# A change to a kernel

A Trainium2 kernel in raw Bass. Each change is traced through the code before it is run; then its result is given, and at the end why.

## The kernel

This version passes the check below.

~~~python
import concourse.bass as bass
from concourse import mybir
from contextlib import ExitStack
def flamingo_block_kernel(nc, x, x_t, ctx_t, g_xattn, g_ffn, wq_t, bq, wk_t, bk,
                          weight_t, gamma, beta, ln_weight, ln_bias_t, out):
    f32 = mybir.dt.float32
    f32r = mybir.dt.float32r
    ALU = mybir.AluOpType
    ACT = mybir.ActivationFunctionType
    AX = mybir.AxisListType
    P = 128
    B, L, N = x.shape
    C = ctx_t.shape[1]
    D = wq_t.shape[1]
    T = L // P
    KN = N // P
    KC = C // P
    EPS = 1e-5
    WHOLE = 2
    WARM = 7
    HALF = T // 2
    es = ExitStack()
    with es:
        def sb(name, shape, dt=f32):
            return es.enter_context(nc.sbuf_tensor(name, shape, dt))
        def pb(name, shape):
            return es.enter_context(nc.psum_tensor(name, shape, f32))
        def sem(name):
            return es.enter_context(nc.semaphore(name))
        wq_sb = sb("wq_sb", [P, KC, D])
        wk_sb = sb("wk_sb", [P, KC, D])
        wq_hi = sb("wq_hi", [P, KC, D], f32r)
        wq_lo = sb("wq_lo", [P, KC, D], f32r)
        wk_hi = sb("wk_hi", [P, KC, D], f32r)
        wk_lo = sb("wk_lo", [P, KC, D], f32r)
        bqk = sb("bqk", [P, 2])
        w_raw = sb("w_raw", [P, KN, N])
        w_sign = sb("w_sign", [P, KN, N], f32r)
        ln_w = sb("ln_w", [P, N])
        gain = sb("gain", [P, N])
        shift = sb("shift", [P, N])
        shift_h = sb("shift_h", [P, N])
        h_swap = sb("h_swap", [P, N])
        lnb_col = sb("lnb_col", [P, KN])
        lnb = sb("lnb", [P, KN, P], f32r)
        gates = sb("gates", [P, 2])
        tanh_g = sb("tanh_g", [P, 2])
        w_maxes = sb("w_maxes", [P, KN])
        w_max = sb("w_max", [P, 1])
        w_scale = sb("w_scale", [P, 1])
        ident = sb("ident", [P, P])
        table_in = sb("table_in", [P, T])
        neg_half = sb("neg_half", [P, T])
        ctx_sb = sb("ctx_sb", [P, B, KC, L])
        ctx_hi = sb("ctx_hi", [P, B - WHOLE, KC, L], f32r)
        ctx_lo = sb("ctx_lo", [P, B - WHOLE, KC, L], f32r)
        x_sb = sb("x_sb", [P, T, N])
        xt_raw = sb("xt_raw", [P, T, KN, P])
        xt_hi = sb("xt_hi", [P, T, KN, P], f32r)
        xt_lo = sb("xt_lo", [P, T, KN, P], f32r)
        q_hi = sb("q_hi", [P, L], f32r)
        q_lo = sb("q_lo", [P, L], f32r)
        q_hi_later = sb("q_hi_later", [P, B, L], f32r)
        q_lo_later = sb("q_lo_later", [P, B, L], f32r)
        k_hi = sb("k_hi", [P, B, L], f32r)
        k_lo = sb("k_lo", [P, B, L], f32r)
        neg_max = sb("neg_max", [P, T])
        row_sum = sb("row_sum", [P, T])
        row_inv = sb("row_inv", [P, T])
        prob = sb("prob", [P, T, L])
        pt_hi = sb("pt_hi", [P, KN, L], f32r)
        pt_lo = sb("pt_lo", [P, KN, L], f32r)
        st1 = sb("st1", [P, T, 6])
        mv1 = sb("mv1", [P, T, 2])
        unread = sb("unread", [P, 2, N])
        neg_mean1 = sb("neg_mean1", [P, T])
        sq_sum1 = sb("sq_sum1", [P, T])
        var1 = sb("var1", [P, T])
        rstd1 = sb("rstd1", [P, T])
        y_scale = sb("y_scale", [P, T])
        y_bias = sb("y_bias", [P, T])
        st2 = sb("st2", [P, T, 6])
        mv2 = sb("mv2", [P, T, 2])
        var2 = sb("var2", [P, T])
        rstd2 = sb("rstd2", [P, T])
        x1 = sb("x1", [P, T, N])
        zw = sb("zw", [P, T, N])
        zt_hi = sb("zt_hi", [P, 2, KN, P], f32r)
        zt_lo = sb("zt_lo", [P, 2, KN, P], f32r)
        ffn = sb("ffn", [P, 3, N])
        ps_score = [pb(f"ps_score{i}", [P, L]) for i in range(2)]
        ps_turn = [pb(f"ps_turn{i}", [P, L]) for i in range(2)]
        ps_y = [pb(f"ps_y{i}", [P, L]) for i in range(2)]
        ps_ffn = [pb(f"ps_ffn{i}", [P, N]) for i in range(2)]
        wq_in = sem("wq_in")
        wk_in = sem("wk_in")
        ctx_in = [[sem(f"ctx_in{b}_{k}") for k in range(KC)] for b in range(B)]
        bias_in = sem("bias_in")
        gates_in = sem("gates_in")
        w_in = [sem(f"w_in{k}") for k in range(KN)]
        rows_in = sem("rows_in")
        swap_in = sem("swap_in")
        table_done = sem("table_done")
        x_in = [sem(f"x_in{t}") for t in range(T)]
        xt_in = [sem(f"xt_in{t}") for t in range(T)]
        out_stored = [sem(f"out_stored{t}") for t in range(T)]
        ident_done = sem("ident_done")
        tanh_done = sem("tanh_done")
        sign_done = sem("sign_done")
        wmax_done = sem("wmax_done")
        scale_done = sem("scale_done")
        half_done = sem("half_done")
        lnb_done = sem("lnb_done")
        gain_done = sem("gain_done")
        shift_done = sem("shift_done")
        w_hi_done = sem("w_hi_done")
        w_lo_done = sem("w_lo_done")
        ctx_hi_done = sem("ctx_hi_done")
        ctx_lo_done = sem("ctx_lo_done")
        proj_ready = sem("proj_ready")
        proj_hi = sem("proj_hi")
        proj_lo = sem("proj_lo")
        q_moved = sem("q_moved")
        score_ready = sem("score_ready")
        pt_ready = sem("pt_ready")
        pt_hi_done = sem("pt_hi_done")
        pt_lo_done = sem("pt_lo_done")
        zt_ready = sem("zt_ready")
        zt_hi_done = sem("zt_hi_done")
        zt_lo_done = sem("zt_lo_done")
        y_ready = sem("y_ready")
        ffn_ready = sem("ffn_ready")
        ffn_evac = sem("ffn_evac")
        max_done = sem("max_done")
        exp_done = sem("exp_done")
        inv_done = sem("inv_done")
        prob_done = sem("prob_done")
        xt_hi_done = sem("xt_hi_done")
        xt_lo_done = sem("xt_lo_done")
        mean1_done = sem("mean1_done")
        square1_done = sem("square1_done")
        var1_done = sem("var1_done")
        scale1_done = sem("scale1_done")
        x_biased = sem("x_biased")
        later_zeroed = sem("later_zeroed")
        rstd1_done = sem("rstd1_done")
        ln1_done = sem("ln1_done")
        x1_done = sem("x1_done")
        stat1 = sem("stat1")
        stat2 = sem("stat2")
        rstd2_done = sem("rstd2_done")
        zw_done = sem("zw_done")
        x1b_done = sem("x1b_done")
        out_done = sem("out_done")
        last_out_done = sem("last_out_done")
        last_stored = sem("last_stored")
        STAT2 = 2 * T + 2
        block = es.enter_context(nc.Block())
        score_first = (ps_score[0], ps_score[1], ps_turn[0], ps_turn[1])
        prob_first = (ps_score[0], ps_score[1], ps_ffn[0], ps_y[1])
        prob_later = (ps_score[0], ps_score[1], ps_y[0], ps_y[1])
        proj_bank = (ps_ffn, ps_y, ps_ffn, ps_turn)
        halves = (slice(0, N // 2), slice(N // 2, N))
        half_bank = (ps_ffn[T % 2], ps_score[0])
        def prob_bank(b, t):
            return (prob_first if isinstance(b, int) else prob_later)[t]
        def score_bank(b, t):
            return score_first[t] if isinstance(b, int) else ps_score[t % 2]
        @block.sync
        def _(sp):
            def load_ctx(b):
                for k in range(KC):
                    sp.dma_start(ctx_sb[:, b, k, :], ctx_t[b, k * P:(k + 1) * P, :]).then_inc(ctx_in[b][k], 16)
            def load_xt(b, t):
                sp.dma_start(xt_raw[:, t, :, :], x_t[b, t, :, :, :]).then_inc(xt_in[t], 16)
            def load_x(b, t):
                sp.dma_start(x_sb[:, t, :], x[b, t * P:(t + 1) * P, :]).then_inc(x_in[t], 16)
            def store(b, t):
                sp.wait_ge(out_done, T * b + t + 1)
                sp.dma_start(out[b, t * P:(t + 1) * P, :], x1[:, t, :]).then_inc(out_stored[t], 16)
            for t in range(T):
                sp.sem_inc(out_stored[t], 16)
            sp.dma_start(wq_sb[:, :, :], wq_t.rearrange("(k p) d -> p k d", p=P)).then_inc(wq_in, 16)
            load_ctx(0)
            sp.dma_start(wk_sb[:, :, :], wk_t.rearrange("(k p) d -> p k d", p=P)).then_inc(wk_in, 16)
            load_ctx(1)
            for t in range(T):
                load_x(0, t)
            for b in range(2, B):
                load_ctx(b)
            for t in range(T):
                load_xt(0, t)
            for k in range(KN):
                sp.dma_start(w_raw[:, k, :], weight_t[k * P:(k + 1) * P, :]).then_inc(w_in[k], 16)
            for row, dst in ((ln_weight, ln_w), (gamma, gain), (beta, shift)):
                sp.dma_start(dst[:, :], row.rearrange("(a n) -> a n", a=1).broadcast_to([P, N]))\
                  .then_inc(rows_in, 16)
            def load_next(b, t):
                sp.wait_ge(x1_done, T * b + t + 1)
                load_x(b + 1, t)
                sp.wait_ge(xt_lo_done, T * b + t + 1)
                load_xt(b + 1, t)
            load_next(0, 0)
            sp.wait_ge(ffn_evac, 1)
            for to, frm in ((slice(0, P // 2), slice(P // 2, P)), (slice(P // 2, P), slice(0, P // 2))):
                sp.dma_start(h_swap[to, :], shift_h[frm, :]).then_inc(swap_in, 16)
            for t in range(1, T):
                load_next(0, t)
            store(0, 0)
            with sp.Fori(1, B - 1) as b:
                store(b - 1, 1)
                load_next(b, 0)
                store(b - 1, 2)
                load_next(b, 1)
                store(b - 1, T - 1)
                for t in range(2, T):
                    load_next(b, t)
                store(b, 0)
            for t in range(1, T):
                store(B - 2, t)
            for t in range(T - 2):
                store(B - 1, t)
            t = T - 1
            sp.wait_ge(last_out_done, 1)
            sp.dma_start(out[B - 1, (t - 1) * P:t * P, :], x1[:, t - 1, :]).then_inc(out_stored[t - 1], 16)
            for h, cols in enumerate(halves):
                sp.wait_ge(last_out_done, 2 + h)
                sp.dma_start(out[B - 1, t * P:(t + 1) * P, cols], x1[:, t, cols]).then_inc(last_stored, 16)
            sp.wait_ge(last_stored, 32)
            for t in range(T):
                sp.wait_ge(out_stored[t], 16 * (B + 1 if t < T - 1 else B))
        @block.tensor
        def _(pe):
            def project(b, j):
                if proj_bank[b] is ps_turn:
                    pe.wait_ge(exp_done, T)
                bank = proj_bank[b][j]
                if b < WHOLE:
                    for k in range(KC):
                        if j == 0:
                            pe.wait_ge(ctx_in[b][k], 16)
                        mm = pe.matmul(bank[:, :], (wq_sb, wk_sb)[j][:, k, :], ctx_sb[:, b, k, :],
                                       start=(k == 0), stop=(k == KC - 1))
                    mm.then_inc(proj_ready, 1)
                    return
                w_hi, w_lo = ((wq_hi, wq_lo), (wk_hi, wk_lo))[j]
                i = b - WHOLE
                pe.wait_ge(w_lo_done, 2)
                pe.wait_ge(ctx_hi_done, i + 1)
                for n, (lhs, rhs) in enumerate(((w_hi, ctx_hi), (w_lo, ctx_hi), (w_hi, ctx_lo))):
                    if n == 2:
                        pe.wait_ge(ctx_lo_done, i + 1)
                    for k in range(KC):
                        mm = pe.matmul(bank[:, :], lhs[:, k, :], rhs[:, i, k, :],
                                       start=(n == 0 and k == 0), stop=(n == 2 and k == KC - 1))
                mm.then_inc(proj_ready, 1)
            def scores(b, t):
                if isinstance(b, int):
                    if t == 0:
                        pe.wait_ge(proj_lo, 2)
                elif t == 0:
                    pe.wait_ge(q_moved, 2 * b)
                elif t >= 2:
                    pe.wait_ge(exp_done, T * b + t - 1)
                for i, (lhs, rhs) in enumerate(((q_hi, k_hi), (q_hi, k_lo), (q_lo, k_hi))):
                    mm = pe.matmul(score_bank(b, t)[:, :], lhs[:, t * P:(t + 1) * P], rhs[:, b, :],
                                   start=(i == 0), stop=(i == 2))
                mm.then_inc(score_ready, 1)
            def turn(bank, src, ready):
                for k in range(KN):
                    mm = pe.transpose(bank[:, k * P:(k + 1) * P], src[:, k * P:(k + 1) * P], ident[:, :])
                mm.then_inc(ready, 1)
            def turn_prob(b, t):
                pe.wait_ge(prob_done, T * b + t + 1)
                if isinstance(b, int):
                    if t >= 2:
                        pe.wait_ge(proj_lo, (5, 4)[t - 2])
                elif t < 2:
                    pe.wait_ge(exp_done, T * b + t + 3)
                else:
                    pe.wait_ge(x1_done, T * (b - 1) + t + 1)
                turn(prob_bank(b, t), prob[:, t, :], pt_ready)
            def turn_ffn(b, t):
                pe.wait_ge(zw_done, T * b + t + 1)
                turn(ps_turn[t % 2], zw[:, t, :], zt_ready)
            def attend(b, t):
                if t == 0:
                    pe.wait_ge(pt_hi_done, T * (b + 1))
                    if not isinstance(b, int):
                        pe.wait_ge(pt_lo_done, T * b + 3)
                pe.wait_ge(xt_lo_done, T * b + t + 1)
                if t >= 2:
                    pe.wait_ge(x1_done, T * b + t - 1)
                for i, (lhs, rhs) in enumerate(((xt_hi, pt_hi), (xt_lo, pt_hi), (xt_hi, pt_lo))):
                    if t == 0 and i == 2:
                        pe.wait_ge(pt_lo_done, T * (b + 1))
                    for k in range(KN):
                        mm = pe.matmul(ps_y[t % 2][:, :], lhs[:, t, k, :], rhs[:, k, :],
                                       start=(k == 0 and i == 0), stop=(k == KN - 1 and i == 2))
                mm.then_inc(y_ready, 1)
            def feed(b, t):
                pe.wait_ge(zt_hi_done, T * b + t + 1)
                pe.wait_ge(ffn_evac, T * b + max(t, 1))
                for i, lhs in enumerate((zt_hi, zt_lo)):
                    if i == 1:
                        pe.wait_ge(zt_lo_done, T * b + t + 1)
                    for k in range(KN):
                        mm = pe.matmul(ps_ffn[(t + 1) % 2][:, :], lhs[:, t % 2, k, :], w_sign[:, k, :],
                                       start=(k == 0 and i == 0), stop=(k == KN - 1 and i == 1))
                mm.then_inc(ffn_ready, 1)
            def back(b):
                scores(b + 1, 0)
                attend(b, 1)
                scores(b + 1, 1)
                turn_ffn(b, 0)
                attend(b, 2)
                turn_ffn(b, 1)
                scores(b + 1, 2)
                scores(b + 1, 3)
                feed(b, 0)
                attend(b, 3)
                turn_ffn(b, 2)
                turn_prob(b + 1, 0)
                turn_prob(b + 1, 1)
                turn_prob(b + 1, 2)
                feed(b, 1)
                turn_prob(b + 1, 3)
                feed(b, 2)
                turn_ffn(b, 3)
                attend(b + 1, 0)
                feed(b, 3)
            def last(b):
                attend(b, 1)
                attend(b, 2)
                turn_ffn(b, 0)
                attend(b, 3)
                turn_ffn(b, 1)
                feed(b, 0)
                turn_ffn(b, 2)
                feed(b, 1)
                turn_ffn(b, 3)
                feed(b, 2)
                t = T - 1
                pe.wait_ge(zt_lo_done, T * (b + 1))
                pe.wait_ge(ffn_evac, T * b + t)
                for h, cols in enumerate(halves):
                    for k in range(KN):
                        for i, lhs in enumerate((zt_hi, zt_lo)):
                            mm = pe.matmul(half_bank[h][:, cols], lhs[:, t % 2, k, :], w_sign[:, k, cols],
                                           start=(k == 0 and i == 0), stop=(k == KN - 1 and i == 1))
                    mm.then_inc(ffn_ready, 1)
            pe.wait_ge(later_zeroed, 2)
            for _ in range(WARM):
                pe.matmul(ps_score[0][:, :], q_hi_later[:, B - 1, :P], q_lo_later[:, B - 1, :],
                          start=True, stop=True)
            pe.wait_ge(wq_in, 16)
            project(0, 0)
            pe.wait_ge(wk_in, 16)
            project(0, 1)
            project(1, 0)
            for t in range(T):
                scores(0, t)
            project(1, 1)
            project(2, 0)
            project(2, 1)
            pe.wait_ge(ident_done, 2)
            turn_prob(0, 0)
            turn_prob(0, 1)
            project(3, 0)
            turn_prob(0, 2)
            turn_prob(0, 3)
            project(3, 1)
            attend(0, 0)
            pe.wait_ge(sign_done, 1)
            pe.wait_ge(lnb_done, 2)
            for k in range(KN):
                mm = pe.matmul(ps_ffn[0][:, :], lnb[:, k, :], w_sign[:, k, :],
                               start=(k == 0), stop=(k == KN - 1))
            mm.then_inc(ffn_ready, 1)
            with pe.Fori(0, B - 1) as b:
                back(b)
            last(B - 1)
        @block.scalar
        def _(act):
            act.wait_ge(half_done, 1)
            nc.scalar.activation(table_in[:, :], neg_half[:, :], ACT.Tanh).then_inc(table_done, 1)
            act.wait_ge(table_done, 1)
            act.dma_start(bqk[:, 0:1], bq.rearrange("(p a) -> p a", a=1)).then_inc(bias_in, 16)
            act.dma_start(bqk[:, 1:2], bk.rearrange("(p a) -> p a", a=1)).then_inc(bias_in, 16)
            act.dma_start(gates[:, 0:1], g_xattn.rearrange("(a n) -> a n", a=1).broadcast_to([P, 1]))\
               .then_inc(gates_in, 16)
            act.dma_start(gates[:, 1:2], g_ffn.rearrange("(a n) -> a n", a=1).broadcast_to([P, 1]))\
               .then_inc(gates_in, 16)
            act.dma_start(lnb_col[:, :], ln_bias_t[:, :]).then_inc(gates_in, 16)
            def round_qk(b, j):
                dst = ((q_hi[:, :] if b == 0 else q_hi_later[:, b - 1, :]), k_hi[:, b, :])[j]
                act.wait_ge(proj_ready, 2 * b + j + 1)
                nc.scalar.activation(dst, proj_bank[b][j][:, :], ACT.Identity,
                                     bias=bqk[:, j:j + 1]).then_inc(proj_hi, 1)
            def round_ctx(b):
                for k in range(KC):
                    act.wait_ge(ctx_in[b][k], 16)
                nc.scalar.activation(ctx_hi[:, b - WHOLE, :, :], ctx_sb[:, b, :, :], ACT.Copy)\
                         .then_inc(ctx_hi_done, 1)
            def exps(b, t):
                act.wait_ge(max_done, T * b + t + 1)
                nc.scalar.activation(prob[:, t, :], score_bank(b, t)[:, :], ACT.Exp,
                                     bias=neg_max[:, t:t + 1], accum_out=row_sum[:, t:t + 1])\
                         .then_inc(exp_done, 1)
            def normalise(b, t):
                act.wait_ge(inv_done, T * b + t + 1)
                nc.scalar.activation(prob[:, t, :], prob[:, t, :], ACT.Copy,
                                     scale=row_inv[:, t:t + 1]).then_inc(prob_done, 1)
            def split_xt(b, t):
                act.wait_ge(xt_in[t], 16 * (b + 1))
                act.wait_ge(y_ready, T * (b - 1) + t + 1)
                nc.scalar.activation(xt_hi[:, t, :, :], xt_raw[:, t, :, :], ACT.Copy)\
                         .then_inc(xt_hi_done, 1)
            def stats_x(b, t):
                act.wait_ge(x_in[t], 16 * (b + 1))
                nc.scalar.activation(unread[:, 0, :], x_sb[:, t, :], ACT.Copy, scale=-1.0 / N,
                                     accum_out=neg_mean1[:, t:t + 1]).then_inc(mean1_done, 1)
                act.wait_ge(mean1_done, HALF * (b - 1) + t + 1)
                if t > 0:
                    act.wait_ge(square1_done, HALF * (b - 1) + t)
                nc.scalar.activation(unread[:, 1, :], x_sb[:, t, :], ACT.Square, bias=neg_mean1[:, t:t + 1],
                                     accum_out=sq_sum1[:, t:t + 1]).then_inc(square1_done, 1)
            def move_q(b):
                nc.scalar.activation(q_hi[:, :], q_hi_later[:, b, :], ACT.Copy).then_inc(q_moved, 1)
                nc.scalar.activation(q_lo[:, :], q_lo_later[:, b, :], ACT.Copy).then_inc(q_moved, 1)
            def bias_x(b):
                act.wait_ge(ln1_done, 2 * b + 1)
                for t in range(T):
                    nc.scalar.activation(x_sb[:, t, :], x_sb[:, t, :], ACT.Identity,
                                         bias=y_bias[:, t:t + 1]).then_inc(x_biased, 1)
            def turned_prob_hi(b, t):
                act.wait_ge(pt_ready, T * b + t + 1)
                nc.scalar.activation(pt_hi[:, :, t * P:(t + 1) * P],
                                     prob_bank(b, t)[:, :].rearrange("p (k m) -> p k m", k=KN), ACT.Copy)\
                         .then_inc(pt_hi_done, 1)
            def turned_ffn_hi(b, t):
                act.wait_ge(zt_ready, T * b + t + 1)
                nc.scalar.activation(zt_hi[:, t % 2, :, :],
                                     ps_turn[t % 2][:, :].rearrange("p (k m) -> p k m", k=KN), ACT.Copy)\
                         .then_inc(zt_hi_done, 1)
            def back(b):
                exps(b + 1, 0)
                stats_x(b + 1, 0)
                exps(b + 1, 1)
                normalise(b + 1, 0)
                turned_ffn_hi(b, 0)
                normalise(b + 1, 1)
                turned_ffn_hi(b, 1)
                exps(b + 1, 2)
                exps(b + 1, 3)
                move_q(b + 1)
                normalise(b + 1, 2)
                normalise(b + 1, 3)
                split_xt(b + 1, 0)
                turned_ffn_hi(b, 2)
                turned_prob_hi(b + 1, 0)
                turned_prob_hi(b + 1, 1)
                turned_prob_hi(b + 1, 2)
                stats_x(b + 1, 1)
                turned_prob_hi(b + 1, 3)
                split_xt(b + 1, 1)
                split_xt(b + 1, 2)
                turned_ffn_hi(b, 3)
                split_xt(b + 1, 3)
                bias_x(b + 1)
            for arrived, w, hi in ((wq_in, wq_sb, wq_hi), (wk_in, wk_sb, wk_hi)):
                act.wait_ge(arrived, 16)
                nc.scalar.activation(hi[:, :, :], w[:, :, :], ACT.Copy).then_inc(w_hi_done, 1)
            act.wait_ge(bias_in, 16 * 2)
            round_qk(0, 0)
            act.wait_ge(gates_in, 16 * 3)
            nc.scalar.activation(tanh_g[:, :], gates[:, :], ACT.Tanh).then_inc(tanh_done, 1)
            round_qk(0, 1)
            nc.scalar.activation(lnb[:, :, :P // 2], lnb_col[:, :].unsqueeze(2).broadcast_to([P, KN, P // 2]),
                                 ACT.Copy).then_inc(lnb_done, 1)
            round_qk(1, 0)
            round_ctx(WHOLE)
            exps(0, 0)
            exps(0, 1)
            exps(0, 2)
            exps(0, 3)
            round_qk(1, 1)
            normalise(0, 0)
            normalise(0, 1)
            round_qk(2, 0)
            normalise(0, 2)
            normalise(0, 3)
            round_qk(2, 1)
            for t in range(T):
                turned_prob_hi(0, t)
            round_qk(3, 0)
            round_qk(3, 1)
            for k in range(KN):
                act.wait_ge(w_in[k], 16)
            nc.scalar.activation(w_sign[:, :, :], w_raw[:, :, :], ACT.Sign).then_inc(sign_done, 1)
            bias_x(0)
            act.wait_ge(xt_hi_done, HALF)
            for t in range(HALF, T):
                act.wait_ge(xt_in[t], 16)
                nc.scalar.activation(xt_hi[:, t, :, :], xt_raw[:, t, :, :], ACT.Copy).then_inc(xt_hi_done, 1)
            act.wait_ge(rows_in, 48)
            nc.scalar.activation(shift[:, :], shift[:, :], ACT.Copy, scale=tanh_g[:, 1:2])\
                     .then_inc(shift_done, 1)
            act.wait_ge(ffn_ready, 1)
            nc.scalar.activation(shift_h[:, :], ps_ffn[0][:, :], ACT.Copy).then_inc(ffn_evac, 1)
            with act.Fori(0, B - 1) as b:
                back(b)
            for t in range(T):
                turned_ffn_hi(B - 1, t)
        @block.vector
        def _(dve):
            def row_max(b, t):
                dve.wait_ge(score_ready, T * b + t + 1)
                nc.vector.tensor_reduce(neg_max[:, t:t + 1], score_bank(b, t)[:, :], AX.X, ALU.max,
                                        negate=True).then_inc(max_done, 1)
            def invert(b, t):
                dve.wait_ge(exp_done, T * b + t + 1)
                nc.vector.reciprocal(row_inv[:, t:t + 1], row_sum[:, t:t + 1]).then_inc(inv_done, 1)
            def rest_qk(b, j):
                dst = ((q_lo[:, :] if b == 0 else q_lo_later[:, b - 1, :]), k_lo[:, b, :])[j]
                hi = ((q_hi[:, :] if b == 0 else q_hi_later[:, b - 1, :]), k_hi[:, b, :])[j]
                dve.wait_ge(proj_hi, 2 * b + j + 1)
                nc.vector.scalar_tensor_tensor(out=dst, in0=proj_bank[b][j][:, :], scalar=bqk[:, j:j + 1],
                                               in1=hi.bitcast(f32), op0=ALU.add, op1=ALU.subtract)\
                         .then_inc(proj_lo, 1)
            def round_ctx(b):
                for k in range(KC):
                    dve.wait_ge(ctx_in[b][k], 16)
                nc.vector.tensor_copy(ctx_hi[:, b - WHOLE, :, :], ctx_sb[:, b, :, :]).then_inc(ctx_hi_done, 1)
            def stats_x(b, tiles):
                for t in tiles:
                    dve.wait_ge(x_in[t], 16 * (b + 1))
                    nc.vector.bn_stats(st1[:, t, :], x_sb[:, t, :]).then_inc(stat1, 1)
                dve.drain()
                for t in tiles:
                    nc.vector.bn_aggr(mv1[:, t, :], st1[:, t, :]).then_inc(stat1, 1)
            def var_x(b):
                first = isinstance(b, int)
                cols = slice(0 if first else HALF, T)
                if not first:
                    dve.wait_ge(square1_done, HALF * b)
                    nc.vector.tensor_scalar(var1[:, :HALF], sq_sum1[:, :HALF], 1.0 / N, EPS,
                                            ALU.mult, ALU.add).then_inc(var1_done, 1)
                dve.wait_ge(stat1, 2 * T + 2 * HALF * b)
                nc.vector.tensor_scalar(var1[:, cols], mv1[:, cols, 1], EPS, None, ALU.add)\
                         .then_inc(var1_done, 1)
            def scale_x(b):
                first = isinstance(b, int)
                cols = slice(0 if first else HALF, T)
                dve.wait_ge(rstd1_done, b + 1)
                nc.vector.tensor_scalar(y_scale[:, :], rstd1[:, :], tanh_g[:, 0:1], None, ALU.mult)\
                         .then_inc(scale1_done, 1)
                dve.wait_ge(scale1_done, b + 1)
                if not first:
                    nc.vector.tensor_tensor(y_bias[:, :HALF], neg_mean1[:, :HALF], y_scale[:, :HALF],
                                            ALU.mult).then_inc(ln1_done, 1)
                nc.vector.scalar_tensor_tensor(out=y_bias[:, cols], in0=mv1[:, cols, 0], scalar=-1.0,
                                               in1=y_scale[:, cols], op0=ALU.mult, op1=ALU.mult)\
                         .then_inc(ln1_done, 1)
            def add_y(b, t):
                dve.wait_ge(out_stored[t], 16 * (b + 1))
                dve.wait_ge(x_biased, T * b + t + 1)
                dve.wait_ge(y_ready, T * b + t + 1)
                nc.vector.scalar_tensor_tensor(out=x1[:, t, :], in0=ps_y[t % 2][:, :],
                                               scalar=y_scale[:, t:t + 1], in1=x_sb[:, t, :],
                                               op0=ALU.mult, op1=ALU.add).then_inc(x1_done, 1)
            def mean_x1(b, t):
                dve.wait_ge(x1_done, T * b + t + 1)
                nc.vector.bn_stats(st2[:, t, :], x1[:, t, :]).then_inc(stat2, 1)
                dve.drain()
                nc.vector.bn_aggr(mv2[:, t, :], st2[:, t, :]).then_inc(stat2, 1)
            def centre(b, t):
                dve.wait_ge(stat2, STAT2 * b + 2 * t + 2 + t // HALF)
                nc.vector.scalar_tensor_tensor(out=zw[:, t, :], in0=x1[:, t, :], scalar=mv2[:, t, 0:1],
                                               in1=ln_w[:, :], op0=ALU.subtract, op1=ALU.mult)\
                         .then_inc(zw_done, 1)
            def var_both(b, half):
                cols = slice(half * HALF, (half + 1) * HALF)
                nc.vector.tensor_scalar(var2[:, cols], mv2[:, cols, 1], 1.0 + EPS, EPS * EPS,
                                        ALU.mult, ALU.add).then_inc(stat2, 1)
            def turned_prob_lo(b, t):
                dve.wait_ge(pt_hi_done, T * b + t + 1)
                cols = slice(t * P, (t + 1) * P)
                nc.vector.tensor_tensor(pt_lo[:, :, cols], prob_bank(b, t)[:, :].rearrange("p (k m) -> p k m", k=KN),
                                        pt_hi[:, :, cols].bitcast(f32), ALU.subtract).then_inc(pt_lo_done, 1)
            def turned_ffn_lo(b, t):
                dve.wait_ge(zt_hi_done, T * b + t + 1)
                nc.vector.tensor_tensor(zt_lo[:, t % 2, :, :],
                                        ps_turn[t % 2][:, :].rearrange("p (k m) -> p k m", k=KN),
                                        zt_hi[:, t % 2, :, :].bitcast(f32), ALU.subtract).then_inc(zt_lo_done, 1)
            def scale_ffn(b, t):
                dve.wait_ge(ffn_ready, 1 + T * b + t + 1)
                if t % HALF == 0:
                    dve.wait_ge(rstd2_done, 2 * b + t // HALF + 1)
                if t >= 2:
                    dve.wait_ge(out_done, T * b + t - 1)
                nc.vector.scalar_tensor_tensor(out=ffn[:, t % 2, :], in0=ps_ffn[(t + 1) % 2][:, :],
                                               scalar=rstd2[:, t:t + 1], in1=gain[:, :],
                                               op0=ALU.mult, op1=ALU.mult).then_inc(ffn_evac, 1)
            def back(b):
                row_max(b + 1, 0)
                mean_x1(b, 0)
                centre(b, 0)
                invert(b + 1, 0)
                add_y(b, 1)
                row_max(b + 1, 1)
                mean_x1(b, 1)
                centre(b, 1)
                invert(b + 1, 1)
                var_both(b, 0)
                turned_ffn_lo(b, 0)
                add_y(b, 2)
                row_max(b + 1, 2)
                turned_ffn_lo(b, 1)
                row_max(b + 1, 3)
                mean_x1(b, 2)
                invert(b + 1, 2)
                centre(b, 2)
                invert(b + 1, 3)
                stats_x(b + 1, (2,))
                add_y(b, 3)
                mean_x1(b, 3)
                scale_ffn(b, 0)
                turned_ffn_lo(b, 2)
                turned_prob_lo(b + 1, 0)
                centre(b, 3)
                var_both(b, 1)
                turned_prob_lo(b + 1, 1)
                turned_prob_lo(b + 1, 2)
                turned_prob_lo(b + 1, 3)
                stats_x(b + 1, (3,))
                var_x(b + 1)
                scale_ffn(b, 1)
                turned_ffn_lo(b, 3)
                scale_x(b + 1)
                scale_ffn(b, 2)
                add_y(b + 1, 0)
                scale_ffn(b, 3)
            def weight_max(k):
                dve.wait_ge(w_in[k], 16)
                nc.vector.tensor_reduce(w_maxes[:, k:k + 1], w_raw[:, k, :], AX.X, ALU.max,
                                        apply_absolute_value=True).then_inc(wmax_done, 1)
            def last(b):
                mean_x1(b, 0)
                centre(b, 0)
                add_y(b, 1)
                mean_x1(b, 1)
                centre(b, 1)
                var_both(b, 0)
                add_y(b, 2)
                turned_ffn_lo(b, 0)
                mean_x1(b, 2)
                centre(b, 2)
                add_y(b, 3)
                turned_ffn_lo(b, 1)
                mean_x1(b, 3)
                centre(b, 3)
                var_both(b, 1)
                scale_ffn(b, 0)
                turned_ffn_lo(b, 2)
                scale_ffn(b, 1)
                turned_ffn_lo(b, 3)
                scale_ffn(b, 2)
                dve.wait_ge(ffn_evac, 1 + T * b + 3)
                dve.wait_ge(x1b_done, T * b + 3)
                nc.vector.tensor_tensor(x1[:, 2, :], x1[:, 2, :], ffn[:, 0, :], ALU.add)\
                         .then_inc(last_out_done, 1)
                dve.wait_ge(x1b_done, T * b + 4)
                t = T - 1
                for h, cols in enumerate(halves):
                    dve.wait_ge(ffn_ready, 1 + T * b + t + 1 + h)
                    nc.vector.scalar_tensor_tensor(out=ffn[:, 2, cols], in0=half_bank[h][:, cols],
                                                   scalar=rstd2[:, t:t + 1], in1=gain[:, cols],
                                                   op0=ALU.mult, op1=ALU.mult).then_inc(ffn_evac, 1)
                    dve.wait_ge(ffn_evac, 1 + T * b + t + 1 + h)
                    nc.vector.tensor_tensor(x1[:, t, cols], x1[:, t, cols], ffn[:, 2, cols], ALU.add)\
                             .then_inc(last_out_done, 1)
            nc.vector.memset(q_lo_later[:, B - 1, :].bitcast(f32), 0.0).then_inc(later_zeroed, 1)
            for j, (w, hi, lo) in enumerate(((wq_sb, wq_hi, wq_lo), (wk_sb, wk_hi, wk_lo))):
                dve.wait_ge(w_hi_done, j + 1)
                nc.vector.tensor_tensor(lo[:, :, :], w[:, :, :], hi[:, :, :].bitcast(f32), ALU.subtract)\
                         .then_inc(w_lo_done, 1)
            dve.wait_ge(bias_in, 16 * 2)
            rest_qk(0, 0)
            stats_x(0, (0,))
            rest_qk(0, 1)
            for t in range(T):
                row_max(0, t)
            rest_qk(1, 0)
            for t in range(T):
                invert(0, t)
            for b in range(WHOLE + 1, B):
                round_ctx(b)
            rest_qk(1, 1)
            stats_x(0, range(1, T))
            var_x(0)
            rest_qk(2, 0)
            weight_max(0)
            rest_qk(2, 1)
            for t in range(T):
                turned_prob_lo(0, t)
            dve.wait_ge(tanh_done, 1)
            scale_x(0)
            rest_qk(3, 0)
            rest_qk(3, 1)
            dve.wait_ge(proj_lo, 2 * 2)
            dve.wait_ge(later_zeroed, 2)
            nc.vector.tensor_copy(q_hi[:, :], q_hi_later[:, 0, :]).then_inc(q_moved, 1)
            nc.vector.tensor_copy(q_lo[:, :], q_lo_later[:, 0, :]).then_inc(q_moved, 1)
            add_y(0, 0)
            weight_max(1)
            weight_max(2)
            weight_max(3)
            dve.wait_ge(wmax_done, KN)
            nc.vector.tensor_reduce(w_max[:, :], w_maxes[:, :], AX.X, ALU.max).then_inc(wmax_done, 1)
            dve.wait_ge(rows_in, 48)
            with dve.Fori(0, B - 1) as b:
                back(b)
            last(B - 1)
        @block.gpsimd
        def _(pool):
            def split_xt(b, t):
                pool.wait_ge(xt_hi_done, T * b + t + 1)
                nc.gpsimd.tensor_tensor(xt_lo[:, t, :, :], xt_raw[:, t, :, :],
                                        xt_hi[:, t, :, :].bitcast(f32), ALU.subtract).then_inc(xt_lo_done, 1)
            def add_shift(b, t):
                pool.wait_ge(zw_done, T * b + t + 1)
                nc.gpsimd.tensor_tensor(x1[:, t, :], x1[:, t, :], shift[:, :], ALU.add).then_inc(x1b_done, 1)
            def add_ffn(b, t):
                pool.wait_ge(ffn_evac, 1 + T * b + t + 1)
                pool.wait_ge(x1b_done, T * b + t + 1)
                nc.gpsimd.tensor_tensor(x1[:, t, :], x1[:, t, :], ffn[:, t % 2, :], ALU.add)\
                         .then_inc(out_done, 1)
            def power1(b):
                pool.wait_ge(var1_done, 2 * b + 1)
                nc.gpsimd.tensor_tensor(rstd1[:, :], var1[:, :], neg_half[:, :], ALU.pow)\
                         .then_inc(rstd1_done, 1)
            def power2(b, half):
                pool.wait_ge(stat2, STAT2 * b + (half + 1) * (2 * HALF + 1))
                cols = slice(half * HALF, (half + 1) * HALF)
                nc.gpsimd.tensor_tensor(rstd2[:, cols], var2[:, cols], neg_half[:, cols], ALU.pow)\
                         .then_inc(rstd2_done, 1)
            def back(b):
                add_shift(b, 0)
                add_shift(b, 1)
                power2(b, 0)
                split_xt(b + 1, 0)
                add_shift(b, 2)
                add_ffn(b, 0)
                add_shift(b, 3)
                power2(b, 1)
                split_xt(b + 1, 1)
                power1(b + 1)
                add_ffn(b, 1)
                split_xt(b + 1, 2)
                add_ffn(b, 2)
                split_xt(b + 1, 3)
                add_ffn(b, 3)
            def last(b):
                add_shift(b, 0)
                add_shift(b, 1)
                power2(b, 0)
                add_shift(b, 2)
                power2(b, 1)
                add_ffn(b, 0)
                add_ffn(b, 1)
                add_shift(b, 3)
            nc.gpsimd.memset(neg_half[:, :], -0.5).then_inc(half_done, 1)
            nc.gpsimd.memset(q_hi_later[:, B - 1, :].bitcast(f32), 0.0).then_inc(later_zeroed, 1)
            nc.gpsimd.memset(ident[:, :], 0.0).then_inc(ident_done, 1)
            pool.wait_ge(ident_done, 1)
            nc.gpsimd.affine_select(out=ident[:, :], in_=ident[:, :], compare_op=ALU.not_equal, fill=1.0,
                                    base=0, pattern=[[-1, P]], channel_multiplier=1).then_inc(ident_done, 1)
            pool.wait_ge(lnb_done, 1)
            nc.gpsimd.tensor_tensor(lnb[:, :, P // 2:], lnb_col[:, :].unsqueeze(2).broadcast_to([P, KN, P // 2]),
                                    lnb[:, :, :P // 2].bitcast(f32), ALU.subtract).then_inc(lnb_done, 1)
            for b in range(WHOLE, B):
                pool.wait_ge(ctx_hi_done, b - WHOLE + 1)
                nc.gpsimd.tensor_tensor(ctx_lo[:, b - WHOLE, :, :], ctx_sb[:, b, :, :],
                                        ctx_hi[:, b - WHOLE, :, :].bitcast(f32), ALU.subtract)\
                         .then_inc(ctx_lo_done, 1)
            for t in range(HALF):
                pool.wait_ge(xt_in[t], 16)
                nc.gpsimd.tensor_copy(xt_hi[:, t, :, :], xt_raw[:, t, :, :]).then_inc(xt_hi_done, 1)
                split_xt(0, t)
                if t == 0:
                    pool.wait_ge(half_done, 1)
                    power1(0)
            pool.wait_ge(wmax_done, KN + 1)
            nc.gpsimd.partition_all_reduce(w_scale[:, :], w_max[:, :], P, bass.bass_isa.ReduceOp.max)\
                     .then_inc(scale_done, 1)
            for t in range(HALF, T):
                split_xt(0, t)
            pool.wait_ge(scale_done, 1)
            pool.wait_ge(tanh_done, 1)
            nc.gpsimd.tensor_tensor(w_scale[:, :], w_scale[:, :], tanh_g[:, 1:2], ALU.mult)\
                     .then_inc(scale_done, 1)
            pool.wait_ge(rows_in, 48)
            pool.wait_ge(scale_done, 2)
            nc.gpsimd.tensor_tensor(gain[:, :], gain[:, :], w_scale[:, 0:1].broadcast_to([P, N]), ALU.mult)\
                     .then_inc(gain_done, 1)
            pool.wait_ge(ffn_evac, 1)
            pool.wait_ge(swap_in, 32)
            nc.gpsimd.tensor_tensor(shift_h[:, :], shift_h[:, :], h_swap[:, :], ALU.add).then_inc(shift_done, 1)
            pool.wait_ge(gain_done, 1)
            pool.wait_ge(shift_done, 2)
            nc.gpsimd.tensor_tensor(shift_h[:, :], shift_h[:, :], gain[:, :], ALU.mult).then_inc(shift_done, 1)
            pool.wait_ge(shift_done, 3)
            nc.gpsimd.tensor_tensor(shift[:, :], shift[:, :], shift_h[:, :], ALU.add).then_inc(shift_done, 1)
            pool.wait_ge(shift_done, 4)
            with pool.Fori(0, B - 1) as b:
                back(b)
            last(B - 1)
def kernel(x, ctx_1024, g_xattn, g_ffn, L0_xattn_Wq, L0_xattn_bq, L0_xattn_Wk, L0_xattn_bk,
           L0_ffn_weight, L0_ffn_gamma, L0_ffn_beta, L0_ffn_ln_weight, L0_ffn_ln_bias):
    import numpy as _np
    import concourse.bacc as _bacc
    from concourse import mybir as _mybir
    from concourse.bass_utils import run_bass_kernel_spmd as _run
    x = _np.asarray(x)
    B, L, N = x.shape
    P = 128
    x_t = x.reshape(B, L // P, P, N // P, P).transpose(0, 1, 4, 3, 2)
    feeds = {
        "x": x,
        "x_t": x_t,
        "ctx_t": _np.asarray(ctx_1024).transpose(0, 2, 1),
        "g_xattn": g_xattn,
        "g_ffn": g_ffn,
        "wq_t": _np.asarray(L0_xattn_Wq).T,
        "bq": L0_xattn_bq,
        "wk_t": _np.asarray(L0_xattn_Wk).T,
        "bk": L0_xattn_bk,
        "weight_t": _np.asarray(L0_ffn_weight).T,
        "gamma": L0_ffn_gamma,
        "beta": L0_ffn_beta,
        "ln_weight": L0_ffn_ln_weight,
        "ln_bias_t": _np.asarray(L0_ffn_ln_bias).reshape(N // P, P).T,
    }
    nc = _bacc.Bacc("TRN2", target_bir_lowering=False, num_devices=1)
    arrays, args = {}, []
    for name, a in feeds.items():
        a = _np.ascontiguousarray(a)
        arrays[f"in_{name}_dram"] = a
        args.append(nc.dram_tensor(f"in_{name}_dram", a.shape, _mybir.dt.from_np(a.dtype),
                                   kind="ExternalInput").ap())
    out = nc.dram_tensor("out_dram", (B, L, N), _mybir.dt.from_np(x.dtype), kind="ExternalOutput").ap()
    flamingo_block_kernel(nc, *args, out)
    r = _run(nc, [arrays], core_ids=[0])
    return r.results[0]["out_dram"]
~~~

## The check

Each version is built for the chip and then run in the instruction-level simulator with its race detector on. The run must end, and the outputs must be finite and agree with the reference within bounds. A version can fail by a data race, a semaphore race, a deadlock, NaN or inf, wrong values, a read of memory that it has not written, or a refusal by the build. The simulator fills memory that was never written with NaN and refuses most reads of bytes that still belong to an earlier tile.

## Change 1, to the kernel above

~~~diff
--- before.py
+++ after.py
@@ -16,7 +16,6 @@
     KN = N // P
     KC = C // P
     EPS = 1e-5
-    WHOLE = 2
     WARM = 7
     HALF = T // 2
     es = ExitStack()
@@ -52,8 +51,8 @@
         table_in = sb("table_in", [P, T])
         neg_half = sb("neg_half", [P, T])
         ctx_sb = sb("ctx_sb", [P, B, KC, L])
-        ctx_hi = sb("ctx_hi", [P, B - WHOLE, KC, L], f32r)
-        ctx_lo = sb("ctx_lo", [P, B - WHOLE, KC, L], f32r)
+        ctx_hi = sb("ctx_hi", [P, B - 1, KC, L], f32r)
+        ctx_lo = sb("ctx_lo", [P, B - 1, KC, L], f32r)
         x_sb = sb("x_sb", [P, T, N])
         xt_raw = sb("xt_raw", [P, T, KN, P])
         xt_hi = sb("xt_hi", [P, T, KN, P], f32r)
@@ -235,7 +234,7 @@
                 if proj_bank[b] is ps_turn:
                     pe.wait_ge(exp_done, T)
                 bank = proj_bank[b][j]
-                if b < WHOLE:
+                if b == 0 or (b, j) == (1, 0):
                     for k in range(KC):
                         if j == 0:
                             pe.wait_ge(ctx_in[b][k], 16)
@@ -244,7 +243,7 @@
                     mm.then_inc(proj_ready, 1)
                     return
                 w_hi, w_lo = ((wq_hi, wq_lo), (wk_hi, wk_lo))[j]
-                i = b - WHOLE
+                i = b - 1
                 pe.wait_ge(w_lo_done, 2)
                 pe.wait_ge(ctx_hi_done, i + 1)
                 for n, (lhs, rhs) in enumerate(((w_hi, ctx_hi), (w_lo, ctx_hi), (w_hi, ctx_lo))):
@@ -400,7 +399,7 @@
             def round_ctx(b):
                 for k in range(KC):
                     act.wait_ge(ctx_in[b][k], 16)
-                nc.scalar.activation(ctx_hi[:, b - WHOLE, :, :], ctx_sb[:, b, :, :], ACT.Copy)\
+                nc.scalar.activation(ctx_hi[:, b - 1, :, :], ctx_sb[:, b, :, :], ACT.Copy)\
                          .then_inc(ctx_hi_done, 1)
             def exps(b, t):
                 act.wait_ge(max_done, T * b + t + 1)
@@ -479,7 +478,7 @@
             nc.scalar.activation(lnb[:, :, :P // 2], lnb_col[:, :].unsqueeze(2).broadcast_to([P, KN, P // 2]),
                                  ACT.Copy).then_inc(lnb_done, 1)
             round_qk(1, 0)
-            round_ctx(WHOLE)
+            round_ctx(2)
             exps(0, 0)
             exps(0, 1)
             exps(0, 2)
@@ -531,7 +530,7 @@
             def round_ctx(b):
                 for k in range(KC):
                     dve.wait_ge(ctx_in[b][k], 16)
-                nc.vector.tensor_copy(ctx_hi[:, b - WHOLE, :, :], ctx_sb[:, b, :, :]).then_inc(ctx_hi_done, 1)
+                nc.vector.tensor_copy(ctx_hi[:, b - 1, :, :], ctx_sb[:, b, :, :]).then_inc(ctx_hi_done, 1)
             def stats_x(b, tiles):
                 for t in tiles:
                     dve.wait_ge(x_in[t], 16 * (b + 1))
@@ -686,18 +685,19 @@
                 nc.vector.tensor_tensor(lo[:, :, :], w[:, :, :], hi[:, :, :].bitcast(f32), ALU.subtract)\
                          .then_inc(w_lo_done, 1)
             dve.wait_ge(bias_in, 16 * 2)
+            round_ctx(1)
             rest_qk(0, 0)
             stats_x(0, (0,))
             rest_qk(0, 1)
+            stats_x(0, (1,))
             for t in range(T):
                 row_max(0, t)
             rest_qk(1, 0)
             for t in range(T):
                 invert(0, t)
-            for b in range(WHOLE + 1, B):
-                round_ctx(b)
+            round_ctx(3)
             rest_qk(1, 1)
-            stats_x(0, range(1, T))
+            stats_x(0, range(2, T))
             var_x(0)
             rest_qk(2, 0)
             weight_max(0)
@@ -779,10 +779,10 @@
             pool.wait_ge(lnb_done, 1)
             nc.gpsimd.tensor_tensor(lnb[:, :, P // 2:], lnb_col[:, :].unsqueeze(2).broadcast_to([P, KN, P // 2]),
                                     lnb[:, :, :P // 2].bitcast(f32), ALU.subtract).then_inc(lnb_done, 1)
-            for b in range(WHOLE, B):
-                pool.wait_ge(ctx_hi_done, b - WHOLE + 1)
-                nc.gpsimd.tensor_tensor(ctx_lo[:, b - WHOLE, :, :], ctx_sb[:, b, :, :],
-                                        ctx_hi[:, b - WHOLE, :, :].bitcast(f32), ALU.subtract)\
+            for b in range(1, B):
+                pool.wait_ge(ctx_hi_done, b - 1 + 1)
+                nc.gpsimd.tensor_tensor(ctx_lo[:, b - 1, :, :], ctx_sb[:, b, :, :],
+                                        ctx_hi[:, b - 1, :, :].bitcast(f32), ALU.subtract)\
                          .then_inc(ctx_lo_done, 1)
             for t in range(HALF):
                 pool.wait_ge(xt_in[t], 16)
~~~

### Trace

1. The diff, in its order.
   - `WHOLE = 2` is removed.
   - `ctx_hi` and `ctx_lo` go from `B - WHOLE` to `B - 1` slots.
   - `project` takes the plain path only for `b == 0` or `(1, 0)`, so `(1, 1)` now uses the split path with `i = b - 1`.
   - The scalar `round_ctx` indexes slot `b - 1` and is called with 2.
   - The vector `round_ctx` indexes slot `b - 1`. `round_ctx(1)` is added before `rest_qk(0, 0)`, and `round_ctx(3)` replaces the loop.
   - `stats_x(0, ...)` is cut into tiles 0, 1 and 2..3.
   - The pool loop for `ctx_lo` runs `range(1, B)`, waiting for `b - 1 + 1` on `ctx_hi_done`.

2. Shapes. `score_first` has four banks indexed by t and `(5, 4)[t - 2]` has two entries, so T = 4 and L = 512. `weight_max(0..3)` and `wmax_done, KN` give KN = 4 and N = 512. `proj_bank` has four entries, so B = 4. Slots 0, 1 and 2 hold batches 1, 2 and 3, and every index used lies in 0..2. KC is not printed. The growth is 2 * KC * 2048 bytes per partition. With KC = 2 the large buffers sum to about 205.8 KB against roughly 213 KB usable per the Trainium skill's SBUF page, which fits. No total can be fixed without KC, so space decides nothing here.

3. Is any use of `WHOLE` left? It was used in the two buffers, in `project`, in both `round_ctx` functions, in the call `round_ctx(WHOLE)`, in the vector loop `range(WHOLE + 1, B)` and in the pool loop. Each of these lines is rewritten. No name is left dangling.

4. The split path for `(1, 1)`. It waits `w_lo_done, 2`, `ctx_hi_done, 1` and, at n = 2, `ctx_lo_done, 1`. It reads `wk_hi`, `wk_lo` and slot 0, and writes `ps_y[1]` with start at n = 0, k = 0 and stop at n = 2, k = KC - 1. One increment of `proj_ready` remains, the fourth, which `round_qk(1, 1)` awaits with 2 * 1 + 1 + 1 = 4. The bank and the count agree with the readers.

5. `project(1, 0)` still takes the plain path with j == 0, so it waits `ctx_in[1][k]` for every k. Batch 1's projection for j = 1 no longer reads `ctx_sb`, so it needs no such wait of its own.

6. The statistics. `stats_x(0, (0,))` adds 2 to `stat1`, `(1,)` adds 2 and `range(2, T)` adds 4, which is 8. `var_x(0)` waits `stat1, 2 * T + 2 * HALF * 0` = 8. Each call drains between `bn_stats` and `bn_aggr`. `x_in[1]` is loaded at the start of the sync queue with no prior wait. Count and order hold.

7. Can the new vector call block the start? `round_ctx(1)` waits `ctx_in[1][k]` at 16, which the sync queue issues before any wait of its own. Then `rest_qk(0, 0)` and the scores follow. No cycle arises from it.

8. The increments of `ctx_hi_done`, by engine: vector `round_ctx(1)`, scalar `round_ctx(2)`, vector `round_ctx(3)`. Waits of 1, 2 and 3 are read as "batch 1", "batch 2" and "batch 3". Question: must the vector's first increment precede the scalar's one?

9. The scalar queue before `round_ctx(2)` waits on `half_done`, `table_done`, `wq_in`, `wk_in`, `bias_in`, `proj_ready` 1, `gates_in`, `proj_ready` 2, `proj_ready` 3 and `ctx_in[2]`. The `proj_ready` values come from `project(0, 0)`, `project(0, 1)` and `project(1, 0)`. On the tensor queue those follow `later_zeroed, 2`, `wq_in`, `ctx_in[0]`, `wk_in` and `ctx_in[1]`. The only vector work among these is the memset of `q_lo_later`, which stands ahead of `round_ctx(1)`. None of the waits depends on `round_ctx(1)`, or on the `w_lo` subtractions that the vector queue performs before it. The two increments are therefore unordered. The Trainium skill's architecture page says engines run in parallel and synchronise only through semaphores.

10. Before the change, the scalar's `round_ctx(WHOLE)` came first, and the vector's `round_ctx(3)` followed `invert(0, t)`, which waits `exp_done`; `exps(0, 0)` stands behind the scalar `round_ctx`. That chain still orders 2 before 3, but nothing like it was added between 1 and 2.

11. Which reader is exposed? The tensor engine's `project(1, 1)` follows `scores(0, 0)`, which waits `proj_lo, 2`. Those increments come from `rest_qk(0, 0)` and `rest_qk(0, 1)`, behind `round_ctx(1)` on the strict-FIFO vector queue, so that reader has another chain to batch 1. `project(2, 0)` wants 2, and both increments are needed for it, since 3 follows 2.

12. The pool loop has no such chain. For b = 1 it runs `pool.wait_ge(ctx_hi_done, 1)` after `ident_done` and `lnb_done, 1`, the latter a scalar increment before `round_qk(1, 0)`. If the scalar's increment for batch 2 lands first, the value is 1 and the pool reads `ctx_hi[:, 0, :, :]`, which `round_ctx(1)` may not have written, as well as `ctx_sb[:, 1]`. So a wait of 1 can be met by either of two increments.

13. How likely is the bad order in time? Scalar `round_ctx(2)` also needs `ctx_in[2]`, queued after the x tiles, and three projections, while the vector needs `ctx_in[1]` and two subtractions. The likely schedule puts the vector first, so the values may well come out right. The ordering is still not enforced.

14. Weighing. Space, shapes, statistics and the tensor waits hold as far as the lines show. The fault is the shared `ctx_hi_done`: unordered increments from two engines, and a pool wait that either one satisfies. The underlying read of `ctx_hi` slot 0 is a data race by consequence, but the ambiguous wait comes first. The forecast is a report of a semaphore race on `ctx_hi_done`.

Verdict before the run: it fails with a semaphore race (chance of passing: 8 in 100).

### Result

The version failed with a semaphore race.

~~~text
SemaphoreRace: Activation (I-677) increments semaphore 142:ctx_hi_done from 1 to 2 and is not ordered after Pool (I-1184)'s wait for it >= 1, which can be met by DVE (I-860) (incremented it to 1) and also by this update: on hardware the wait may pass after either.
~~~

## Trying a fix

Step 9 found it: Activation (I-677) is scalar `round_ctx(2)`, DVE (I-860) is `round_ctx(1)`, and Pool (I-1184) waits on `ctx_hi_done` for 1. The added `round_ctx(1)` set it off. The repair must order the scalar's increment after DVE's, so the scalar queue waits for that count.

~~~diff
--- before.py
+++ after.py
@@ -479,4 +479,5 @@
                                  ACT.Copy).then_inc(lnb_done, 1)
             round_qk(1, 0)
+            act.wait_ge(ctx_hi_done, 1)
             round_ctx(2)
             exps(0, 0)
~~~

With the wait, batch 1 counts first, then batch 2; batch 3 still follows through `exps` and `invert`, so each count names one batch. The main risk is a deadlock, but before `round_ctx(1)` the vector queue needs only `w_hi_done`, `bias_in` and `ctx_in[1]`, none of which depends on the new wait. No count or space changes. A second fault hidden by the first remains possible but looks unlikely. Chance of passing: 93 in 100.

The patched version passed the check.

The run confirms that the added wait cures the fault: the scalar's increment for batch 2 now follows the vector's for batch 1. The patched version was not run on a chip. The rest of the change stays. Given up is the freedom of scalar `round_ctx(2)` to run before `round_ctx(1)`; `exps` never had it, since its `max_done` comes from `row_max`, behind `round_ctx(1)` on the vector queue. The word "must" before the run was too strong: ordering the scalar's increment after Pool's wait, or a separate semaphore per batch, would also be safe.

## Why change 1 failed

The rule behind the message: with increments of 1, as here, a wait on a count that the waiting engine does not already know to be reached through another chain is safe only if each increment it does not count is ordered after that wait, or after the increments it counts. Before the change, Activation's own increment came first and `exp_done` held the vector's behind it. By the code a chip could be harmed: if Activation came first, Pool could subtract an unwritten `ctx_hi` slot, and `project(1, 1)` would use the bad `ctx_lo` (not run).

The trace in hindsight. The forecast was right. Steps 9 and 12 decided it: step 9 shows that Activation's waits never reach `round_ctx(1)`, and step 12 finds the Pool wait that either increment meets. Step 13's guess that the vector comes first agrees with the run, where DVE made the count 1. Step 2 took KC = 2 only as an example, since KC is not printed; the result settles only that the build did not refuse the space. The read of `ctx_hi` slot 0 named in step 14 is ordered in the patched version, where a count of 1 can come only from the vector.

To carry over. When a change adds a producer on another engine to a counting semaphore, check for each wait value that the increments are forced into the order the value assumes; a likely timing order is not enough.
